# A change to a kernel

A Trainium2 kernel in raw Bass. Each change is traced through the code before it is run; then its result is given, and at the end why.

## The inputs

From the reference program:

~~~python
kernel_name = 'mk_metaformer_d2_conv_nchw256_r4_5c0ffc'
~~~

The reference program's inputs, by name, type and shape:

~~~text
x: float32 [4, 64, 56, 56]
L0_conv_conv1_w: float32 [16, 64]
L0_conv_bn_gamma: float32 [16]
L0_conv_bn_beta: float32 [16]
L0_conv_bn_mean: float32 [16]
L0_conv_bn_var: float32 [16]
L0_conv_conv2_w: float32 [196, 16]
L0_conv_conv2_b: float32 [196]
L0_ffn_gate_w: float32 [64, 16]
L0_ffn_gate_b: float32 [16]
L0_ffn_w1: float32 [16, 64, 128]
L0_ffn_w2: float32 [16, 64, 128]
L0_ffn_w3: float32 [16, 128, 64]
L1_conv_S1s: float32 [48, 64, 3, 3]
L1_conv_S2s: float32 [6, 72, 64]
L1_conv_U1s: float32 [6, 8, 64]
L1_conv_U2s: float32 [432, 64, 3, 3]
L1_conv_bias: float32 [64]
L1_ffn_U_i: float32 [64, 64]
L1_ffn_V_i: float32 [64, 64]
L1_ffn_b_i: float32 [64]
L1_ffn_U_f: float32 [64, 64]
L1_ffn_V_f: float32 [64, 64]
L1_ffn_b_f: float32 [64]
L1_ffn_U_c: float32 [64, 64]
L1_ffn_V_c: float32 [64, 64]
L1_ffn_b_c: float32 [64]
L1_ffn_U_o: float32 [64, 64]
L1_ffn_V_o: float32 [64, 64]
L1_ffn_b_o: float32 [64]
~~~

## The kernel

This version passes the check below. Parts that the changes do not touch are left out, as marked.

~~~python
# ... lines 1 to 5 stand in the diff
I32 = mybir.dt.int32
U32 = mybir.dt.uint32
ACT = mybir.ActivationFunctionType
ALU = mybir.AluOpType
AX = mybir.AxisListType
B, C, H, W = 4, 64, 56, 56
Q = B // 2
TOK = Q * W
K7, PAD7 = 7, 3
G, GC, CR = 4, 16, 16
E, HID = 16, 128
# ... lines 17 to 26 left out
LEAD = 4
LAG = 6
XN_ROWS = PAD7 + H + LEAD
N3_TOP = 5
N3_ROWS = N3_TOP + H + 3
X_ROWS = H + LEAD + 1
FIRST = LEAD + 4
# ... lines 34 to 63 stand in the diff
        def sb(name, shape, dt=F32):
            return ctx.enter_context(nc.sbuf_tensor(name, shape, dt))
# ... lines 66 to 69 left out
        X = sb("X", [128, X_ROWS, Q, W])
        XN = sb("XN", [128, XN_ROWS, Q, W + 2 * PAD7])
        N3 = sb("N3", [128, N3_ROWS, Q, W + 2])
        SL = sb("SL", [128, 4, Q, W])
        XC = sb("XC", [128, 4, Q, W])
        SQ = sb("SQ", [128, 4, Q, W])
        VE = sb("VE", [TOK, 4, 2])
        RS_Y = sb("RS_Y", [TOK, 4, 2])
        RSE = sb("RSE", [TOK, 4, 2, C])
        RSB = sb("RSB", [128, 4, Q, W])
        CST = sb("CST", [128, 4])
        XN2 = sb("XN2", [128, TOK])
        XN4 = sb("XN4", [128, TOK])
        XD2 = sb("XD2", [128, 2, TOK], F16)
        XD4 = sb("XD4", [128, 2, TOK], F16)
        X4S = sb("X4S", [128, 2 * TOK], F16)
        RES2A = sb("RES2A", [128, Q, W])
        RES2 = sb("RES2", [128, Q, W])
        RES3A = sb("RES3A", [128, Q, W])
        RES3 = sb("RES3", [128, Q, W])
        RES4A = sb("RES4A", [128, Q, W])
        RES4 = sb("RES4", [128, Q, W])
# ... lines 92 to 107 left out
        RED = sb("RED", [128, TOK], F16)
        ACC = sb("ACC", [128, 4 * TOK])
        PD = sb("PD", [128, 4 * TOK])
        PA = sb("PA", [128, 3 * TOK])
        STG = sb("STG", [128, 2, E, HID])
        WM = sb("WM", [128, 2, 2, E, HID], F16)
        W3 = sb("W3", [128, E, C])
        GW = sb("GW", [128, 2, E])
# ... lines 116 to 118 left out
        DP = sb("DP", [128, TOK], F16)
        DH = sb("DH", [2 * E, TOK], F16)
        XS = sb("XS", [128, 2 * TOK], F16)
        LG = sb("LG", [TOK, 2, E])
# ... lines 123 to 125 left out
        IXF = sb("IXF", [TOK, 2, 8])
        PT = sb("PT", [TOK, 2])
        PW = sb("PW", [TOK, 2, 2])
        DM = sb("DM", [TOK, 2, 2, E])
        IOTI = sb("IOTI", [TOK, E], I32)
        IOT = sb("IOT", [TOK, E])
        SI = sb("SI", [128, EG * 2 * TOK])
        VV = sb("VV", [128, EG * 2 * TOK])
        DBS = sb("DBS", [128, EG * 2 * TOK])
        HD = sb("HD", [128, 2, EG, 2, TOK])
# ... lines 136 to 160 left out
        ID = sb("ID", [128, 128])
        IDUP = sb("IDUP", [128, 2, 2, 128], F16)
        MEAN = sb("MEAN", [128, 128])
        MEAN2 = sb("MEAN2", [128, 2])
        GATES = [pb(f"GATES{k}") for k in range(2)]
        CT = pb("CT")
        TAPB = pb("TAPB")
        H1B = pb("H1B")
        H2B = pb("H2B")
        DB = pb("DB")
        YB = pb("YB")
# ... lines 172 to 175 left out
        REDF = TAPB[64:96, TOK:2 * TOK]
        YE, YC = YB[:, 0:TOK], YB[:, TOK:2 * TOK]
# ... lines 178 to 183 stand in the diff
         wm_hi, wm_lo, lead_mean, lead_xc, lead_sq, lead_var, lead_ve, lead_rs, lead_rsb, lead_rsc, lead_xn) = sems(
            "ld_x ld_rest ld_w ld_inv ld_exp set_pool set_act set_dve set_pe setup_step mean_set rep_set wc_set h_set "
            "wm_hi wm_lo lead_mean lead_xc lead_sq lead_var lead_ve lead_rs lead_rsb lead_rsc lead_xn")
# ... lines 187 to 194 stand in the diff
            "xs_done")
        (h1_done, si_done, h2_done, v_done, db_done, dbs_done, hd_done, hd7_done, w3_done) = expert_sems = sems(
            "h1_done si_done h2_done v_done db_done dbs_done hd_done hd7_done w3_done")
        (conv_done, slot3_done, slot2_done, res4a_done, res4_done) = row_sems = sems(
            "conv_done slot3_done slot2_done res4a_done res4_done")
        (dupx_done, x4_done, pre0_done, pre1_done, gates_done, step_in, o1_done, cell_done,
         t_done, rec_done, hd1_done, hd2_done, h_done, ocopy_done, oadd_done, ostored) = lstm_sems = sems(
            "dupx_done x4_done pre0_done pre1_done gates_done step_in o1_done cell_done "
            "t_done rec_done hd1_done hd2_done h_done ocopy_done oadd_done ostored")
# ... lines 204 to 210 stand in the diff
        ctx.enter_context(nc.allow_non_contiguous_dma(reason="small weights, transposed once"))
# ... lines 212 to 264 left out
        def window(row_j, i, j0, n):
            a = XN[:, row_j + i, :, j0:j0 + W]
            return bass.AP(a.tensor, a.offset, [a.ap[0], [1, n], a.ap[1], a.ap[2]])
# ... lines 268 to 274 stand in the diff
            pool.wait_ge(done, base + 1)
            for k in range(2):
                pool.tensor_tensor(RSE[:, 2 * k:2 * k + 2], RS_Y[:, 2 * k:2 * k + 2].unsqueeze(3).broadcast_to([TOK, 2, 2, C]),
                                   const(CONE, RSE[:, 2 * k:2 * k + 2]), ALU.mult).then_inc(done, 1)
        def out_half(pool, j, half):
            r = j - LAG
            ws = slice(half * HALF, (half + 1) * HALF)
            pool.wait_ge(h_done, 1 + r * W + (half + 1) * HALF)
            pool.wait_ge(ostored, 16 + 32 * r)
            for p in range(2):
                h = HIST[64 * p:64 * p + 64, ws, :].rearrange("z w (q p) -> z p q w", p=2)[:, p]
                pool.tensor_tensor(OUT[64 * p:64 * p + 64, :, ws], h,
                                   CST[64 * p:64 * p + 64, CHALF:CHALF + 1].unsqueeze(1).broadcast_to([64, Q, HALF]),
                                   ALU.mult).then_inc(ocopy_done, 1)
# ... lines 289 to 296 stand in the diff
            rsqrt_spread(pool, rs_step, 1 + RSN * j)
            pool.wait_ge(rsc_done, 1 + j + 1)
            pool.wait_ge(dup_done, 1 + j)
            pool.wait_ge(dupx_done, 1 + j)
# ... lines 301 to 304 left out
            pool.tensor_tensor(XN4[:, :].rearrange("z (q w) -> z q w", q=Q), XC[:, 3], RSB[:, 3], ALU.mult).then_inc(xn4_done, 1)
            x = 1 + XDN * j
            for k, (xd, xn) in enumerate(((XD2, XN2), (XD4, XN4))):
                s = 2 * k + 1
                pool.tensor_tensor(xd[:, 0].rearrange("z (q w) -> z q w", q=Q), XC[:, s], RSB[:, s], ALU.mult).then_inc(xd_step, 1)
# ... lines 310 to 325 stand in the diff
            pool.tensor_copy(RES2A[:, :, :], SL[:, 1]).then_inc(cp_step, 1)
            pool.tensor_copy(RES3A[:, :, :], SL[:, 2]).then_inc(cp_step, 1)
# ... lines 328 to 331 left out
            for xd, xn in ((XD2, XN2), (XD4, XN4)):
                pool.tensor_tensor(xd[:, 1], xn[:, :], xd[:, 0], ALU.subtract).then_inc(xd_step, 1)
            a = 1 + ACN * j
            for k in range(NG):
                if involution and k < NT:
# ... lines 337 to 389 stand in the diff
            pool.memset(W2T[:, :], 0.0).then_inc(set_pool, 1)
            pool.memset(BF[:, :, :], 0.0)
            pool.memset(GW[:, :, :], 0.0).then_inc(set_pool, 1)
# ... lines 393 to 424 left out
            pool.memset(N3[:, :, :, :], 0.0).then_inc(set_pool, 1)
            pool.wait_ge(lead_rsc, 2)
            pool.wait_ge(set_dve, 1)
# ... lines 428 to 498 stand in the diff
        def act_row(act, j, involution, lstm, experts, pre):
            for t in range(W):
# ... lines 501 to 513 left out
        def _(act):
# ... lines 515 to 536 left out
            with rows(act, LAG, H) as j:
                act_row(act, j, True, True, True, True)
# ... lines 539 to 585 stand in the diff
                        .then_inc(slot2_done, 1)
# ... lines 587 to 641 stand in the diff
            for t in range(W):
                if lstm:
# ... lines 644 to 773 left out
        def prefill(pe, c, k):
# ... lines 775 to 777 left out
            d, g = divmod(k - 3, 3)
# ... lines 779 to 792 stand in the diff
            for m in range(a, b):
                last = pe.matmul(TAPB[:, m * TOK:(m + 1) * TOK], WT[:, i * K7 + j0 + m].rearrange("z p g c -> z (p g c)"),
                                 RED[:, :], start=(m == 0), stop=True, skip_group_check=True)
            return last
# ... lines 797 to 807 left out
        def duplicate(pe, bank, xd):
            for p in range(2):
                for d in range(2):
                    last = pe.matmul(bank[:, p * TOK:(p + 1) * TOK], IDUP[:, d, p, :], xd[:, d, :],
# ... lines 812 to 868 stand in the diff
                    if k == 0:
                        pe.wait_ge(step_in, 1 + 2 * (j - LAG) * W)
# ... lines 871 to 898 stand in the diff
                        last = pe.matmul(DB[:, (2 * m + p) * TOK:(2 * m + p + 1) * TOK], SEL[:, p, EG * k + m, :], DP[:, :],
# ... lines 900 to 906 stand in the diff
                    if k == PRODUCTS - 1:
# ... lines 908 to 920 stand in the diff
                            pe.wait_ge(res4a_done, 1 + j + 1)
                        last = expert_out(pe, k, m, k == 0 and m == 0 and not pre)
# ... lines 923 to 952 stand in the diff
                    duplicate(pe, GATES[0], XD4).then_inc(dupx_done, 1)
# ... lines 954 to 966 left out
        def _(pe):
            pe.wait_ge(mean_set, 1)
            pe.wait_ge(ld_x, 16 * N_X)
# ... lines 970 to 979 stand in the diff
            pe.matmul(DB[0:96, 256:258], REP[0:CR, 0:96], BNS[:, :], start=True, stop=True, skip_group_check=True)
# ... lines 981 to 994 left out
            for k in range(9):
                bank, a = (H1B, C * k) if k < 8 else (H2B, 0)
# ... lines 997 to 1028 left out
~~~

## The check

Each version is built for the chip and then run in the instruction-level simulator with its race detector on. The run must end, and the outputs must be finite and agree with the reference within bounds. A version can fail by a data race, a semaphore race, a deadlock, NaN or inf, wrong values, a read of memory that it has not written, or a refusal by the build. The simulator fills memory that was never written with NaN and refuses most reads of bytes that still belong to an earlier tile.

## Change 1, to the kernel above

~~~diff
--- before.py
+++ after.py
@@ -1,5 +1,6 @@
 import concourse.bass as bass
 from concourse import mybir
+from collections import namedtuple
 from contextlib import ExitStack
 F32 = mybir.dt.float32
 F16 = mybir.dt.float16
@@ -34,30 +35,40 @@
 EG = 2
 NG = E // EG
 NT = K7
-MEAN_AT, XC_AT, SQ_AT, VAR_AT, VE_AT, RSB_AT, RSC_AT = (0, 1), (1, 2), 3, (4, 5), 6, (10, 11), 12
-CONV1_AT, RELU_AT, RED_AT = 2, (4, 5), 7
-EX0, EXP = 12, 5
-H1_AT = [EX0 + EXP * k for k in range(NG)]
-SI_AT = [s + 1 for s in H1_AT]
-H2_AT = [s + 1 for s in H1_AT]
-DB_AT = [s + 2 for s in H1_AT]
-VV_AT = [(s + 2, s + 3) for s in H1_AT]
-DBS_AT = [s + 4 for s in H1_AT[:-1]] + [H1_AT[-1] + 3]
-W3_AT = [(s + 8, s + 9) for s in H1_AT[:-1]] + [(H1_AT[-1] + 5, H1_AT[-1] + 6)]
-TAPA_AT = [s + 3 for s in H1_AT[:NT]]
-TAPD_AT = [(s + 4, s + 5) for s in H1_AT[:NT]]
-PROD_AT = [(s + 4, s + 5) for s in H1_AT[:NT]]
-CONV_AT = [2, 6, 7, 14, 19, 24, 29, 34, 39]
-LOGIT_AT, LG_AT, MAX_AT, IDX_AT, NM_AT, TANH_AT, PW_AT = 16, 18, 23, 28, 24, 27, 29
-GAT_AT, IXF_AT, DM_AT, DT_AT, DP_AT, DPLO_AT = 0, 3, ((4, 5), (6, 8)), (8, 9), 10, 11
-DUPX_AT, X4_AT = 44, 47
-DUP_AT, XS_AT = 54, 55
-OUT3_AT, OUT2_AT = 54, 53
+Places = namedtuple("Places", """MEAN MEAN_ORDER XC SQ VAR VE RSB RSC CONV1 RELU RED H1 SI H2 DB VV DBS HD W3 TAPA PA TAPD PROD CONV
+LOGIT LG MAX IDX NM TANH PW GAT IXF DM DT DP DPLO DUPX X4 DUP XS OUT3 OUT2 PRE0""")
+def main_places():
+    s = [12 + 5 * k for k in range(NG)]
+    return Places(
+        MEAN=(0, 1), MEAN_ORDER=(0, 1), XC=(1, 2), SQ=3, VAR=(4, 5), VE=6, RSB=(10, 11), RSC=12,
+        CONV1=2, RELU=(4, 5), RED=7,
+        H1=s, SI=[t + 1 for t in s], H2=[t + 1 for t in s], DB=[t + 2 for t in s], VV=[(t + 2, t + 3) for t in s],
+        DBS=[t + 4 for t in s[:-1]] + [s[-1] + 3], HD=[],
+        W3=[(t + 8, t + 9) for t in s[:-1]] + [(s[-1] + 5, s[-1] + 6)],
+        TAPA=[t + 3 for t in s[:NT]], PA=[], TAPD=[(t + 4, t + 5) for t in s[:NT]], PROD=[(t + 4, t + 5) for t in s[:NT]],
+        CONV=[2, 6, 7, 14, 19, 24, 29, 34, 39],
+        LOGIT=16, LG=18, MAX=23, IDX=28, NM=24, TANH=27, PW=29,
+        GAT=0, IXF=3, DM=((4, 5), (6, 8)), DT=(8, 9), DP=10, DPLO=11, DUPX=44, X4=47, DUP=54, XS=55, OUT3=54, OUT2=53,
+        PRE0={51: (0, 1, 2), 52: (3, 4), 53: (5, 6), 54: (7, 8)})
+def head_places():
+    s = [12 + 5 * k for k in range(NG)]
+    return Places(
+        MEAN=(2, 6), MEAN_ORDER=(1, 0), XC=(4, 7), SQ=8, VAR=(15, 15), VE=16, RSB=(27, 27), RSC=28,
+        CONV1=0, RELU=(1, 1), RED=2,
+        H1=[3] + [t + 2 for t in s[:-1]], SI=[4] + [t + 3 for t in s[:-1]], H2=[7] + [t + 3 for t in s[:-1]],
+        DB=s, VV=[(t + 1, t + 1) for t in s], DBS=[], HD=[t + 3 for t in s],
+        W3=[(t + 5, t + 6) for t in s[:-1]] + [(s[-1] + 5, s[-1] + 5)],
+        TAPA=[5] + [t + 4 for t in s[:NT - 1]], PA=[6] + s[1:NT], TAPD=[(t + 1, t + 1) for t in s[:NT]],
+        PROD=[(t + 2, t + 2) for t in s[:NT]],
+        CONV=[13, 15, 20, 25, 30, 35, 42, 45, 48],
+        LOGIT=41, LG=46, MAX=47, IDX=49, NM=48, TANH=50, PW=51,
+        GAT=0, IXF=0, DM=((0, 0), (0, 0)), DT=(1, 1), DP=2, DPLO=3, DUPX=50, X4=51, DUP=53, XS=54, OUT3=54, OUT2=54,
+        PRE0={55: tuple(range(9))})
 OUT_FREE_AT = (13, 48)
 PRODUCTS = 3 + 2 * 3
 PRE1_AT = {3: (0, 1, 2, 3, 4), 6: (5, 6, 7, 8)}
-PRE0_AT = {51: (0, 1, 2), 52: (3, 4), 53: (5, 6), 54: (7, 8)}
 SLOT = (2, 0, 1)
+MAIN, HEAD = main_places(), head_places()
 def build_program(nc, x, conv1_w, bn_gamma, bn_beta, bn_mean, bn_var, conv2_w, conv2_b, gate_w, gate_b,
                   w1, w2, w3, S1s, S2s, U1s, U2s, conv_bias, U_i, V_i, b_i, U_c, V_c, b_c, U_o, V_o, b_o, out):
     with ExitStack() as ctx:
@@ -178,6 +189,16 @@
         LOGITS = YB[0:TOK, 2 * TOK:2 * TOK + 2 * E]
         DT = TAPB[0:2 * E, 0:TOK]
         X4D = GATES[0][:, 0:2 * TOK]
+        def means(lstm):
+            return ((H1B, H2B) if lstm else GATES)
+        def variance(lstm):
+            return H2B[0:TOK, 0:8] if lstm else CT[0:TOK, 128:136]
+        def spread(lstm):
+            return DB if lstm else GATES[1]
+        def logits(lstm):
+            return LOGITS if lstm else CT[0:TOK, 144:144 + 2 * E]
+        def dispatch(lstm):
+            return DT if lstm else YB[0:2 * E, 256:256 + TOK]
         def sems(names):
             return [sem(n) for n in names.split()]
         (ld_x, ld_rest, ld_w, ld_inv, ld_exp, set_pool, set_act, set_dve, set_pe, setup_step, mean_set, rep_set, wc_set, h_set,
@@ -187,8 +208,8 @@
         (mean_done, xc_done, sq_done, var_done, ve_done, rs_step, rsb_done, rsc_done, xn_done, xn4_done, xd_step, cp_ready, cp_step) = \
             norm_sems = sems(
             "mean_done xc_done sq_done var_done ve_done rs_step rsb_done rsc_done xn_done xn4_done xd_step cp_ready cp_step")
-        (conv1_done, relu_done, redlo_done, tapa_done, cpa_done, tapd_done, prod_done, acc_step, slot1_done) = inv_sems = sems(
-            "conv1_done relu_done redlo_done tapa_done cpa_done tapd_done prod_done acc_step slot1_done")
+        (conv1_done, relu_done, redlo_done, tapa_done, cpa_done, pa_done, tapd_done, prod_done, acc_step, slot1_done) = inv_sems = sems(
+            "conv1_done relu_done redlo_done tapa_done cpa_done pa_done tapd_done prod_done acc_step slot1_done")
         (logit_done, gat_ready, gat_step, nm_done, tanh_done, pw_done, ixf_done, dm_done, dT_done, dp_step, dup_done,
          xs_done) = gate_sems = sems(
             "logit_done gat_ready gat_step nm_done tanh_done pw_done ixf_done dm_done dT_done dp_step dup_done "
@@ -204,7 +225,7 @@
         counted = norm_sems + inv_sems + gate_sems + expert_sems + row_sems + lstm_sems
         E_SKIP, C_SKIP = 2, 4
         left_out = {h1_done: E_SKIP * NG, si_done: E_SKIP * NG, h2_done: E_SKIP * NG, v_done: E_SKIP * NG * 2,
-                    db_done: E_SKIP * NG, dbs_done: E_SKIP * NG, hd_done: E_SKIP * NG, hd7_done: E_SKIP, w3_done: E_SKIP * NG,
+                    db_done: E_SKIP * NG, dbs_done: LAG * NG, cpa_done: LAG * NT, hd_done: E_SKIP * NG, hd7_done: E_SKIP, w3_done: E_SKIP * NG,
                     conv_done: C_SKIP, slot3_done: C_SKIP, dupx_done: C_SKIP, x4_done: C_SKIP,
                     pre0_done: C_SKIP}
         N_X = 2 * Q
@@ -268,7 +289,7 @@
         RSN = 3
         CPN = 4
         XDN = 4
-        ACN = 3 * NT + 1
+        ACN = 2 * NT + 1
         GAT = 3
         def rsqrt_spread(pool, done, base):
             pool.tensor_tensor(RS_Y[:, :, :], VE[:, :, :], const(CMHALF, VE[:, :, :]), ALU.pow).then_inc(done, 1)
@@ -289,8 +310,70 @@
             pool.wait_ge(ocopy_done, 1 + 4 * r + 2 * half + 2)
             pool.tensor_tensor(OUT[:, :, ws], OUT[:, :, ws], RES4[:, :, ws], ALU.add).then_inc(oadd_done, 1)
         def acc(k):
-            return 3 * k - 1 if k else 0
-        def pool_row(pool, j, involution, lstm, experts):
+            return 2 * k - 1 if k else 0
+        def accumulate(pool, j, k):
+            a = 1 + ACN * j + acc(k)
+            pool.wait_ge(pa_done, 1 + NT * j + k + 1)
+            if k == 0:
+                pool.wait_ge(prod_done, 1 + 2 * NT * j + 2)
+            else:
+                pool.wait_ge(acc_step, a)
+            pool.tensor_tensor(ACC[:, 0:3 * TOK], ACC[:, 0:3 * TOK], PA[:, :], ALU.add).then_inc(acc_step, 1)
+            if k:
+                pool.wait_ge(prod_done, 1 + 2 * NT * j + 2 * k + 2)
+                pool.wait_ge(acc_step, a + 1)
+                pool.tensor_tensor(ACC[:, :], ACC[:, :], PD[:, :], ALU.add).then_inc(acc_step, 1)
+        def slot1(pool, j):
+            n = 1 + ACN * j + 2 * NT - 1
+            pool.wait_ge(acc_step, n)
+            pool.tensor_tensor(ACC[:, 0:2 * TOK], ACC[:, 0:2 * TOK], ACC[:, 2 * TOK:4 * TOK], ALU.add).then_inc(acc_step, 1)
+            pool.wait_ge(acc_step, n + 1)
+            pool.tensor_tensor(ACC[:, 0:TOK], ACC[:, 0:TOK], ACC[:, TOK:2 * TOK], ALU.add).then_inc(acc_step, 1)
+            pool.wait_ge(acc_step, n + 2)
+            pool.wait_ge(cp_step, 1 + CPN * j + 4)
+            pool.tensor_tensor(SL[:, 1], ACC[:, 0:TOK].rearrange("z (q w) -> z q w", q=Q), X[:, j, :, :],
+                               ALU.add).then_inc(slot1_done, 1)
+        def pool_head_row(pool, j):
+            pool.wait_ge(slot1_done, 1 + j)
+            pool.wait_ge(slot2_done, 1 + j)
+            pool.wait_ge(slot3_done, 1 + j)
+            pool.wait_ge(cp_step, 1 + CPN * j)
+            pool.sem_inc(cp_ready, 1)
+            pool.tensor_copy(RES2[:, :, :], RES2A[:, :, :]).then_inc(cp_step, 1)
+            pool.tensor_copy(RES3[:, :, :], RES3A[:, :, :]).then_inc(cp_step, 1)
+            pool.wait_ge(cp_step, 1 + CPN * j + 2)
+            pool.sem_inc(cp_ready, 1)
+            pool.tensor_copy(RES4A[:, :, :], SL[:, 3]).then_inc(res4a_done, 1)
+            pool.tensor_copy(RES2A[:, :, :], SL[:, 1]).then_inc(cp_step, 1)
+            pool.tensor_copy(RES3A[:, :, :], SL[:, 2]).then_inc(cp_step, 1)
+            accumulate(pool, j, 0)
+            accumulate(pool, j, 1)
+            pool.wait_ge(ve_done, 1 + 2 * j + 2)
+            pool.wait_ge(rsb_done, 1 + j)
+            pool.wait_ge(rs_step, 1 + RSN * j)
+            rsqrt_spread(pool, rs_step, 1 + RSN * j)
+            accumulate(pool, j, 2)
+            pool.tensor_copy(SL[:, 0], X[:, j + (LEAD + 1), :, :])
+            accumulate(pool, j, 3)
+            pool.wait_ge(rsc_done, 1 + j + 1)
+            pool.wait_ge(dup_done, 1 + j)
+            pool.wait_ge(dupx_done, 1 + j)
+            pool.tensor_tensor(XN[:, j + (LEAD + PAD7), :, PAD7:PAD7 + W], XC[:, 0], RSB[:, 0], ALU.mult)
+            pool.tensor_tensor(XN2[:, :].rearrange("z (q w) -> z q w", q=Q), XC[:, 1], RSB[:, 1], ALU.mult)
+            pool.tensor_tensor(N3[:, j + (N3_TOP - 3), :, 1:1 + W], XC[:, 2], RSB[:, 2], ALU.mult).then_inc(xn_done, 1)
+            pool.tensor_tensor(XN4[:, :].rearrange("z (q w) -> z q w", q=Q), XC[:, 3], RSB[:, 3], ALU.mult).then_inc(xn4_done, 1)
+            accumulate(pool, j, 4)
+            for k, xd in enumerate((XD2, XD4)):
+                pool.tensor_tensor(xd[:, 0].rearrange("z (q w) -> z q w", q=Q), XC[:, 2 * k + 1], RSB[:, 2 * k + 1],
+                                   ALU.mult).then_inc(xd_step, 1)
+            accumulate(pool, j, 5)
+            pool.wait_ge(xn4_done, 1 + j + 1)
+            pool.wait_ge(xd_step, 1 + XDN * j + 2)
+            for xd, xn in ((XD2, XN2), (XD4, XN4)):
+                pool.tensor_tensor(xd[:, 1], xn[:, :], xd[:, 0], ALU.subtract).then_inc(xd_step, 1)
+            accumulate(pool, j, 6)
+            slot1(pool, j)
+        def pool_row(pool, j, involution):
             pool.wait_ge(ve_done, 1 + 2 * j + 2)
             pool.wait_ge(rsb_done, 1 + j)
             pool.wait_ge(rs_step, 1 + RSN * j)
@@ -310,16 +393,13 @@
             pool.wait_ge(slot2_done, 1 + j)
             pool.wait_ge(slot3_done, 1 + j)
             pool.wait_ge(cp_step, 1 + CPN * j)
-            if lstm:
-                pool.wait_ge(res4a_done, 1 + j)
-                pool.wait_ge(oadd_done, 1 + 2 * (j - LAG))
+            pool.wait_ge(res4a_done, 1 + j)
+            pool.wait_ge(oadd_done, 1 + 2 * (j - LAG))
             pool.sem_inc(cp_ready, 1)
-            if lstm:
-                pool.tensor_copy(RES4[:, :, :], RES4A[:, :, :]).then_inc(res4_done, 1)
+            pool.tensor_copy(RES4[:, :, :], RES4A[:, :, :]).then_inc(res4_done, 1)
             pool.tensor_copy(RES2[:, :, :], RES2A[:, :, :]).then_inc(cp_step, 1)
             pool.tensor_copy(RES3[:, :, :], RES3A[:, :, :]).then_inc(cp_step, 1)
-            if lstm:
-                pool.wait_ge(res4_done, 1 + j - LAG + 1)
+            pool.wait_ge(res4_done, 1 + j - LAG + 1)
             pool.wait_ge(cp_step, 1 + CPN * j + 2)
             pool.sem_inc(cp_ready, 1)
             pool.tensor_copy(RES4A[:, :, :], SL[:, 3]).then_inc(res4a_done, 1)
@@ -337,53 +417,35 @@
                     pool.wait_ge(cpa_done, 1 + NT * j + k + 1)
                     pool.tensor_tensor(PA[:, :].rearrange("z (k q w) -> z k q w", k=3, q=Q),
                                        PA[:, :].rearrange("z (k q w) -> z k q w", k=3, q=Q), window(j, k, 4, 3),
-                                       ALU.mult).then_inc(acc_step, 1)
-                if experts:
-                    pool.wait_ge(v_done, 1 + 2 * NG * j + 2 * k + (2 if k < NG - 1 else 1))
-                    pool.wait_ge(dbs_done, 1 + NG * j + k + 1)
-                    pool.wait_ge(w3_done, NG * j + k)
-                    if k < NG - 1:
-                        pool.tensor_tensor(HD[:, k % 2].rearrange("z e p n -> z (e p n)"), VV[:, :], DBS[:, :],
-                                           ALU.mult).then_inc(hd_done, 1)
-                    else:
-                        for m, done in enumerate((hd7_done, hd_done)):
-                            s = slice(2 * TOK * m, 2 * TOK * (m + 1))
-                            if m:
-                                pool.wait_ge(v_done, 1 + 2 * NG * j + 2 * k + 2)
-                            pool.tensor_tensor(HD[:, k % 2, m].rearrange("z p n -> z (p n)"), VV[:, s], DBS[:, s],
-                                               ALU.mult).then_inc(done, 1)
+                                       ALU.mult).then_inc(pa_done, 1)
+                pool.wait_ge(v_done, 1 + 2 * NG * j + 2 * k + (2 if k < NG - 1 else 1))
+                pool.wait_ge(dbs_done, 1 + NG * j + k + 1)
+                pool.wait_ge(w3_done, NG * j + k)
+                if k < NG - 1:
+                    pool.tensor_tensor(HD[:, k % 2].rearrange("z e p n -> z (e p n)"), VV[:, :], DBS[:, :],
+                                       ALU.mult).then_inc(hd_done, 1)
+                else:
+                    for m, done in enumerate((hd7_done, hd_done)):
+                        s = slice(2 * TOK * m, 2 * TOK * (m + 1))
+                        if m:
+                            pool.wait_ge(v_done, 1 + 2 * NG * j + 2 * k + 2)
+                        pool.tensor_tensor(HD[:, k % 2, m].rearrange("z p n -> z (p n)"), VV[:, s], DBS[:, s],
+                                           ALU.mult).then_inc(done, 1)
                 if involution and k < NT:
-                    n = acc(k)
-                    if k == 0:
-                        pool.wait_ge(prod_done, 1 + 2 * NT * j + 2)
-                    pool.wait_ge(acc_step, a + n + 1)
-                    pool.tensor_tensor(ACC[:, 0:3 * TOK], ACC[:, 0:3 * TOK], PA[:, :], ALU.add).then_inc(acc_step, 1)
-                    if k:
-                        pool.wait_ge(prod_done, 1 + 2 * NT * j + 2 * k + 2)
-                        pool.wait_ge(acc_step, a + n + 2)
-                        pool.tensor_tensor(ACC[:, :], ACC[:, :], PD[:, :], ALU.add).then_inc(acc_step, 1)
-                if lstm and k == 3:
+                    accumulate(pool, j, k)
+                if k == 3:
                     if involution:
                         pool.wait_ge(acc_step, a + acc(k + 1))
                     pool.wait_ge(hd_done, 1 + NG * j + k + 1)
                     out_half(pool, j, 0)
             if involution:
-                n = a + 3 * NT - 1
-                pool.wait_ge(acc_step, n)
-                pool.tensor_tensor(ACC[:, 0:2 * TOK], ACC[:, 0:2 * TOK], ACC[:, 2 * TOK:4 * TOK], ALU.add).then_inc(acc_step, 1)
-                pool.wait_ge(acc_step, n + 1)
-                pool.tensor_tensor(ACC[:, 0:TOK], ACC[:, 0:TOK], ACC[:, TOK:2 * TOK], ALU.add).then_inc(acc_step, 1)
-                pool.wait_ge(acc_step, n + 2)
-                pool.wait_ge(cp_step, 1 + CPN * j + 4)
-                pool.tensor_tensor(SL[:, 1], ACC[:, 0:TOK].rearrange("z (q w) -> z q w", q=Q), X[:, j, :, :],
-                                   ALU.add).then_inc(slot1_done, 1)
+                slot1(pool, j)
             else:
                 pool.wait_ge(cp_step, 1 + CPN * j + 4)
                 pool.tensor_tensor(SL[:, 1], CST[:, CZERO:CZERO + 1].unsqueeze(1).broadcast_to([128, Q, W]),
                                    CST[:, CZERO:CZERO + 1].unsqueeze(1).broadcast_to([128, Q, W]), ALU.mult).then_inc(slot1_done, 1)
-            if lstm:
-                pool.wait_ge(slot1_done, 1 + j + 1)
-                out_half(pool, j, 1)
+            pool.wait_ge(slot1_done, 1 + j + 1)
+            out_half(pool, j, 1)
         @block.gpsimd
         def _(pool):
             pool.memset(W1C[:, :, :, :], 0.0).then_inc(set_pool, 1)
@@ -428,71 +490,73 @@
             for i in range(LEAD):
                 pool.tensor_tensor(XN[:, i + PAD7, :, PAD7:PAD7 + W], XC[:, i], RSB[:, i], ALU.mult).then_inc(lead_xn, 1)
             with rows(pool, 0, 2) as j:
-                pool_row(pool, j, True, False, False)
+                pool_head_row(pool, j)
             pool.wait_ge(ld_rest, 16 * N_X)
             with rows(pool, 2, LAG) as j:
-                pool_row(pool, j, True, False, True)
+                pool_head_row(pool, j)
             with rows(pool, LAG, H) as j:
-                pool_row(pool, j, True, True, True)
+                pool_row(pool, j, True)
             with rows(pool, H, H + LAG) as j:
-                pool_row(pool, j, False, True, True)
+                pool_row(pool, j, False)
         def act_fill(act, j, t, involution, lstm, experts, pre):
-            if t == SQ_AT:
+            P = MAIN if lstm else HEAD
+            if t == P.SQ:
                 act.wait_ge(xc_done, 1 + 2 * j + 2)
                 act.activation(SQ[:, :, :, :], XC[:, :, :, :], ACT.Square).then_inc(sq_done, 1)
-            if t == VE_AT:
+            if t == P.VE:
                 act.wait_ge(var_done, 1 + j + 1)
                 act.wait_ge(rs_step, 1 + RSN * j)
-                vb = H2B[0:TOK, 0:8].rearrange("z (s p) -> z s p", s=4)
+                vb = variance(lstm).rearrange("z (s p) -> z s p", s=4)
                 for k, eps in ((0, LN_C_EPS), (1, LN_T_EPS)):
                     act.activation(VE[:, k:4:2], vb[:, k:4:2], ACT.Copy, bias=eps).then_inc(ve_done, 1)
-            if t == RSC_AT:
+            if t == P.RSC:
                 act.wait_ge(rsb_done, 1 + j + 1)
                 act.wait_ge(xn4_done, 1 + j)
-                act.activation(RSB[:, :, :, :].rearrange("z s q w -> z (s q w)"), DB[:, 0:4 * TOK], ACT.Copy).then_inc(rsc_done, 1)
+                act.activation(RSB[:, :, :, :].rearrange("z s q w -> z (s q w)"), spread(lstm)[:, 0:4 * TOK], ACT.Copy)\
+                    .then_inc(rsc_done, 1)
             if involution:
-                if t == RELU_AT[0]:
+                if t == P.RELU[0]:
                     act.wait_ge(conv1_done, 1 + j + 1)
                     act.wait_ge(redlo_done, 1 + j)
                     act.activation(RED[0:96, :], TAPB[0:96, 0:TOK], ACT.Relu, scale=BN[0:96, 0:1], bias=BN[0:96, 1:2])\
                         .then_inc(relu_done, 1)
-                if t == RELU_AT[1]:
+                if t == P.RELU[1]:
                     act.activation(REDF, TAPB[64:96, 0:TOK], ACT.Relu, scale=BN[64:96, 0:1], bias=BN[64:96, 1:2])\
                         .then_inc(relu_done, 1)
-                if t in TAPA_AT:
-                    k = TAPA_AT.index(t)
+                if lstm and t in P.TAPA:
+                    k = P.TAPA.index(t)
                     act.wait_ge(tapa_done, 1 + NT * j + k + 1)
-                    act.wait_ge(acc_step, 1 + ACN * j + (acc(k - 1) + 2 if k else 0))
+                    act.wait_ge(acc_step, 1 + ACN * j + (acc(k - 1) + 1 if k else 0))
                     act.activation(PA[:, :], TAPB[:, 0:3 * TOK], ACT.Copy).then_inc(cpa_done, 1)
-            if t == NM_AT:
+            if t == P.NM:
                 act.wait_ge(gat_step, 1 + GAT * j + 2)
                 act.activation(NMX[:, :], MX[:, :, 1], ACT.Copy, scale=-0.5).then_inc(nm_done, 1)
-            if t == TANH_AT:
+            if t == P.TANH:
                 act.wait_ge(nm_done, 1 + j + 1)
                 for p in range(2):
                     act.activation(PT[:, p:p + 1], MX[:, p, 0:1], ACT.Tanh, scale=0.5, bias=NMX[:, p:p + 1]).then_inc(tanh_done, 1)
-            if t == PW_AT:
+            if t == P.PW:
                 act.wait_ge(tanh_done, 1 + 2 * j + 2)
                 act.wait_ge(dm_done, 1 + 2 * j + 2)
                 for m, v in ((0, 0.5), (1, -0.5)):
                     act.activation(PW[:, :, m], PT[:, :], ACT.Copy, scale=v, bias=0.5).then_inc(pw_done, 1)
-            if t == DP_AT:
+            if t == P.DP:
                 act.wait_ge(dT_done, 1 + j + 1)
                 for dst in (DP, DH):
-                    act.activation(dst[0:2 * E, :], DT, ACT.Copy).then_inc(dp_step, 1)
-            if t == XS_AT:
+                    act.activation(dst[0:2 * E, :], dispatch(lstm), ACT.Copy).then_inc(dp_step, 1)
+            if t == P.XS:
                 act.wait_ge(dup_done, 1 + j + 1)
                 act.activation(XS[:, :], H1B[:, 0:2 * TOK], ACT.Copy).then_inc(xs_done, 1)
-            if pre and t == X4_AT:
+            if pre and t == P.X4:
                 act.wait_ge(dupx_done, 1 + j + 1)
                 act.activation(X4S[:, :], X4D[:, :], ACT.Copy).then_inc(x4_done, 1)
-            if experts and t in SI_AT:
-                k = SI_AT.index(t)
+            if experts and t in P.SI:
+                k = P.SI.index(t)
                 act.wait_ge(h1_done, 1 + NG * j + k + 1)
                 act.wait_ge(v_done, 1 + 2 * NG * j + 2 * k)
                 act.activation(SI[:, :], H1B[:, 0:EG * 2 * TOK], ACT.Silu, scale=1 / WSCALE).then_inc(si_done, 1)
-            if experts and t in DBS_AT:
-                k = DBS_AT.index(t)
+            if experts and lstm and t in P.DBS:
+                k = P.DBS.index(t)
                 act.wait_ge(db_done, 1 + NG * j + k + 1)
                 act.wait_ge(hd_done, 1 + NG * j + k)
                 act.activation(DBS[:, :], DB[:, 0:EG * 2 * TOK], ACT.Copy).then_inc(dbs_done, 1)
@@ -539,47 +603,67 @@
             with rows(act, H, H + LAG) as j:
                 act_row(act, j, False, True, True, True)
         def dve_fill(dve, j, t, involution, lstm, experts, pre):
-            for k in range(2):
-                if t == XC_AT[k]:
+            P = MAIN if lstm else HEAD
+            for n, k in enumerate(P.MEAN_ORDER):
+                if t == P.XC[n]:
                     s = slice(2 * k, 2 * k + 2)
-                    dve.wait_ge(mean_done, 1 + 2 * j + k + 1)
+                    dve.wait_ge(mean_done, 1 + 2 * j + n + 1)
                     dve.tensor_tensor(XC[:, s].rearrange("z s q w -> z (s q w)"), SL[:, s].rearrange("z s q w -> z (s q w)"),
-                                      (H1B, H2B)[k][:, 0:2 * TOK], ALU.subtract).then_inc(xc_done, 1)
-            if involution and t == RED_AT:
+                                      means(lstm)[k][:, 0:2 * TOK], ALU.subtract).then_inc(xc_done, 1)
+            if involution and t == P.RED:
                 dve.wait_ge(relu_done, 1 + 2 * j + 2)
                 dve.tensor_tensor(RED[64:96, :], REDF, RED[64:96, :], ALU.subtract).then_inc(redlo_done, 1)
+            if t in P.PA:
+                k = P.PA.index(t)
+                dve.wait_ge(tapa_done, 1 + NT * j + k + 1)
+                dve.wait_ge(acc_step, 1 + ACN * j + (acc(k - 1) + 1 if k else 0))
+                dve.tensor_tensor(PA[:, :].rearrange("z (k q w) -> z k q w", k=3, q=Q),
+                                  TAPB[:, 0:3 * TOK].rearrange("z (k q w) -> z k q w", k=3, q=Q), window(j, k, 4, 3),
+                                  ALU.mult).then_inc(pa_done, 1)
             if experts:
                 for h in range(2):
-                    if t in [v[h] for v in VV_AT]:
-                        k = [v[h] for v in VV_AT].index(t)
+                    if t in [v[h] for v in P.VV]:
+                        k = [v[h] for v in P.VV].index(t)
                         s = slice(2 * TOK * h, 2 * TOK * (h + 1))
                         if h == 0:
                             dve.wait_ge(db_done, 1 + NG * j + k + 1)
                         dve.tensor_tensor(VV[:, s], SI[:, s], H2B[:, s], ALU.mult).then_inc(v_done, 1)
             if involution:
                 for h in range(2):
-                    if t in [v[h] for v in PROD_AT]:
-                        k = [v[h] for v in PROD_AT].index(t)
+                    if t in [v[h] for v in P.PROD]:
+                        k = [v[h] for v in P.PROD].index(t)
                         s = slice(2 * TOK * h, 2 * TOK * (h + 1))
-                        dve.wait_ge(tapd_done, 1 + 2 * NT * j + 2 * k + h + 1)
+                        dve.wait_ge(tapd_done, 1 + 2 * NT * j + 2 * k + (h + 1 if lstm else 2))
                         dve.tensor_tensor((PD if k else ACC)[:, s].rearrange("z (k q w) -> z k q w", k=2, q=Q),
                                           TAPB[:, s].rearrange("z (k q w) -> z k q w", k=2, q=Q), window(j, k, 2 * h, 2),
                                           ALU.mult).then_inc(prod_done, 1)
-            gating(dve, j, t)
-            if t == DPLO_AT:
+            if experts and t in P.HD:
+                k = P.HD.index(t)
+                dve.wait_ge(v_done, 1 + 2 * NG * j + 2 * k + 2)
+                dve.wait_ge(w3_done, NG * j + k)
+                if k < NG - 1:
+                    dve.tensor_tensor(HD[:, k % 2].rearrange("z e p n -> z (e p n)"), VV[:, :], DB[:, 0:EG * 2 * TOK],
+                                      ALU.mult).then_inc(hd_done, 1)
+                else:
+                    for m, done in enumerate((hd7_done, hd_done)):
+                        s = slice(2 * TOK * m, 2 * TOK * (m + 1))
+                        dve.tensor_tensor(HD[:, k % 2, m].rearrange("z p n -> z (p n)"), VV[:, s], DB[:, s],
+                                          ALU.mult).then_inc(done, 1)
+            gating(dve, j, t, P, lstm)
+            if t == P.DPLO:
                 dve.wait_ge(dp_step, 1 + 3 * j + 2)
-                dve.tensor_tensor(DP[32:64, :], DT, DH[:, :], ALU.subtract).then_inc(dp_step, 1)
+                dve.tensor_tensor(DP[32:64, :], dispatch(lstm), DH[:, :], ALU.subtract).then_inc(dp_step, 1)
             if lstm and t == OUT_FREE_AT[0]:
                 dve.wait_ge(ocopy_done, 1 + 4 * (j - LAG))
                 dve.sem_inc(gat_ready, 1)
             if lstm and t == OUT_FREE_AT[1]:
                 dve.wait_ge(ocopy_done, 1 + 4 * (j - LAG) + 2)
                 dve.sem_inc(gat_ready, 1)
-            if pre and t == OUT3_AT:
+            if pre and t == P.OUT3:
                 dve.wait_ge(w3_done, 1 + NG * (j + 1))
                 dve.scalar_tensor_tensor(out=SL[:, 3], in0=YC.rearrange("z (q w) -> z q w", q=Q), scalar=CB[:, 0:1],
                                          in1=RES3[:, :, :], op0=ALU.add, op1=ALU.add).then_inc(slot3_done, 1)
-            if t == OUT2_AT:
+            if t == P.OUT2:
                 if experts:
                     dve.wait_ge(w3_done, 1 + NG * (j + 1))
                     dve.tensor_tensor(SL[:, 2], RES2[:, :, :], YE.rearrange("z (q w) -> z q w", q=Q), ALU.add)\
@@ -587,55 +671,58 @@
                 else:
                     dve.wait_ge(cp_step, 1 + CPN * j + 4)
                     dve.tensor_copy(SL[:, 2], RES2[:, :, :]).then_inc(slot2_done, 1)
-        def gating(dve, j, t):
+        def gating(dve, j, t, P, lstm):
             a = 1 + GAT * j
-            if t == GAT_AT:
+            if t == P.GAT:
                 dve.wait_ge(pw_done, 1 + 2 * j)
                 dve.wait_ge(dT_done, 1 + j)
                 dve.wait_ge(gat_step, a)
                 dve.sem_inc(gat_ready, 1)
-            if t == IXF_AT:
+            if t == P.IXF:
                 dve.tensor_copy(IXF[:, :, 0:2], IX[:, :, 0:2]).then_inc(ixf_done, 1)
             for p in range(2):
                 for m in range(2):
-                    if t == DM_AT[p][m]:
+                    if t == P.DM[p][m]:
                         if p == 0 and m == 0:
                             dve.wait_ge(ixf_done, 1 + j + 1)
                         last = dve.tensor_scalar(DM[:, m, p, :], IOT[:, :], IXF[:, p, m:m + 1], PW[:, p, m:m + 1],
                                                  ALU.is_equal, ALU.mult)
                         if p == 1:
                             last.then_inc(dm_done, 1)
-            if t == LG_AT:
+            if t == P.LG:
                 dve.wait_ge(logit_done, 1 + j + 1)
                 dve.tensor_tensor(LG[:, :, :].rearrange("z p e -> z (p e)"), GBB[:, :, :].rearrange("z p e -> z (p e)"),
-                                  LOGITS, ALU.add).then_inc(gat_step, 1)
-            if t == MAX_AT:
+                                  logits(lstm), ALU.add).then_inc(gat_step, 1)
+            if t == P.MAX:
                 dve.wait_ge(gat_step, a + 1)
                 dve.wait_ge(tanh_done, 1 + 2 * j)
                 dve.sem_inc(gat_ready, 1)
                 for p in range(2):
                     last = dve.max(MX[:, p, :], LG[:, p, :])
                 last.then_inc(gat_step, 1)
-            if t == IDX_AT:
+            if t == P.IDX:
                 dve.wait_ge(gat_step, a + 2)
                 dve.sem_inc(gat_ready, 1)
                 for p in range(2):
                     last = dve.max_index(IX[:, p, :], MX[:, p, :], LG[:, p, :])
                 last.then_inc(gat_step, 1)
         def fill_registers(dve, j, t, involution, lstm, experts):
-            if lstm and t < W - 1:
+            P = MAIN if lstm else HEAD
+            if not lstm:
+                return
+            if t < W - 1:
                 n = (j - LAG) * W + t + 1
                 dve.to_reg(1 + n + 1)
                 dve.to_reg(1 + 2 * n + 2)
-            if t == DM_AT[0][0]:
+            if t == P.DM[0][0]:
                 dve.to_reg(1 + j + 1)
-            if t == RED_AT:
+            if t == P.RED:
                 dve.to_reg(1 + 2 * j + 2)
             for k in range(NG):
-                if experts and t == VV_AT[k][0]:
+                if experts and t == P.VV[k][0]:
                     dve.to_reg(1 + NG * j + k + 1)
-                if involution and k < NT and t in PROD_AT[k]:
-                    h = PROD_AT[k].index(t)
+                if involution and k < NT and t in P.PROD[k]:
+                    h = P.PROD[k].index(t)
                     dve.to_reg(1 + 2 * NT * j + 2 * k + h + 1)
                     dve.to_reg(window(j, k, 2 * h, 2).offset)
         def dve_row(dve, j, involution, lstm, experts, pre):
@@ -779,14 +866,14 @@
             xs = X4S[:, :].rearrange("z (p q w) -> z p q w", p=2, q=Q)[:, :, :, c * HALF:(c + 1) * HALF]
             return pe.matmul(GATES[c][:, SLOT[g] * TOK:(SLOT[g] + 1) * TOK].rearrange("z (q p t) -> z p q t", q=Q, p=2),
                              UX[:, d, g].rearrange("z m c -> z (m c)"), xs, start=False, stop=False, skip_group_check=True)
-        def variances(pe, a, b):
+        def variances(pe, bank, a, b):
             for k in range(a, b):
-                last = pe.matmul(H2B[0:TOK, 2 * k:2 * k + 2], SQ[:, k].rearrange("z q w -> z (q w)"), MEAN2[:, :],
+                last = pe.matmul(bank[:, 2 * k:2 * k + 2], SQ[:, k].rearrange("z q w -> z (q w)"), MEAN2[:, :],
                                  start=True, stop=True, skip_group_check=True)
             return last
-        def spread_rs(pe, a, b):
+        def spread_rs(pe, bank, a, b):
             for k in range(a, b):
-                last = pe.matmul(DB[:, k * TOK:(k + 1) * TOK], RSE[:, k].rearrange("z p c -> z (p c)"),
+                last = pe.matmul(bank[:, k * TOK:(k + 1) * TOK], RSE[:, k].rearrange("z p c -> z (p c)"),
                                  ID[0:TOK, 0:TOK], start=True, stop=True, skip_group_check=True)
             return last
         def taps(pe, i, j0, a, b):
@@ -812,57 +899,65 @@
                                      start=(p == 0 and d == 0), stop=(d == 1), skip_group_check=True)
             return last
         def pe_fill(pe, j, t, involution, lstm, experts, pre):
-            for k in range(2):
-                if t == MEAN_AT[k]:
-                    if k == 0:
-                        pe.wait_ge(slot1_done, 1 + j)
+            P = MAIN if lstm else HEAD
+            for n, k in enumerate(P.MEAN_ORDER):
+                if t == P.MEAN[n]:
+                    if n == 0:
                         pe.wait_ge(xs_done, 1 + j)
                         pe.wait_ge(xn4_done, 1 + j)
                         pe.wait_ge(sq_done, 1 + j)
+                    if k == 0:
+                        pe.wait_ge(slot1_done, 1 + j)
+                        if not lstm:
+                            pe.wait_ge(x4_done, 1 + j)
                     else:
                         pe.wait_ge(slot2_done, 1 + j)
                         pe.wait_ge(slot3_done, 1 + j)
-                    pe.matmul((H1B, H2B)[k][:, 0:2 * TOK], MEAN[:, :], SL[:, 2 * k:2 * k + 2].rearrange("z s q w -> z (s q w)"),
+                    pe.matmul(means(lstm)[k][:, 0:2 * TOK], MEAN[:, :], SL[:, 2 * k:2 * k + 2].rearrange("z s q w -> z (s q w)"),
                               start=True, stop=True, skip_group_check=True).then_inc(mean_done, 1)
             if involution:
-                if t == CONV1_AT:
+                if t == P.CONV1:
                     pe.wait_ge(prod_done, 1 + 2 * NT * j)
                     pe.matmul(TAPB[0:96, 0:TOK], W1C[:, :, :, :].rearrange("z r p o -> z (r p o)"),
                               XN[:, j + PAD7, :, PAD7:PAD7 + W], start=True, stop=True).then_inc(conv1_done, 1)
-                if t in TAPA_AT:
-                    k = TAPA_AT.index(t)
+                if t in P.TAPA:
+                    k = P.TAPA.index(t)
                     if k == 0:
                         pe.wait_ge(redlo_done, 1 + j + 1)
-                        pe.wait_ge(dp_step, 1 + 3 * j + 3)
+                        if lstm:
+                            pe.wait_ge(dp_step, 1 + 3 * j + 3)
                     else:
                         pe.wait_ge(prod_done, 1 + 2 * NT * j + 2 * k)
                     taps(pe, k, 4, 0, 3).then_inc(tapa_done, 1)
-                if t in [v[0] for v in TAPD_AT]:
-                    k = [v[0] for v in TAPD_AT].index(t)
-                    pe.wait_ge(cpa_done, 1 + NT * j + k + 1)
+                if t in [v[0] for v in P.TAPD]:
+                    k = [v[0] for v in P.TAPD].index(t)
+                    pe.wait_ge(cpa_done if lstm else pa_done, 1 + NT * j + k + 1)
                     if k > 1:
-                        pe.wait_ge(acc_step, 1 + ACN * j + acc(k - 1) + 3)
+                        pe.wait_ge(acc_step, 1 + ACN * j + acc(k - 1) + 2)
                     taps(pe, k, 0, 0, 3).then_inc(tapd_done, 1)
+                    if not lstm:
+                        taps(pe, k, 0, 3, 4).then_inc(tapd_done, 1)
             for k in range(2):
-                if t == VAR_AT[k]:
+                if t == P.VAR[k]:
                     if k == 0:
                         pe.wait_ge(sq_done, 1 + j + 1)
-                    last = variances(pe, 2 * k, 2 * k + 2)
+                    last = variances(pe, variance(lstm), 2 * k, 2 * k + 2)
                     if k == 1:
                         last.then_inc(var_done, 1)
             for k in range(2):
-                if t == RSB_AT[k]:
+                if t == P.RSB[k]:
                     if k == 0:
                         pe.wait_ge(rs_step, 1 + RSN * j + 3)
-                        pe.wait_ge(dbs_done, 1 + NG * j)
-                    last = spread_rs(pe, 2 * k, 2 * k + 2)
+                        if lstm:
+                            pe.wait_ge(dbs_done, 1 + NG * j)
+                    last = spread_rs(pe, spread(lstm), 2 * k, 2 * k + 2)
                     if k == 1:
                         last.then_inc(rsb_done, 1)
-            if t == LOGIT_AT:
+            if t == P.LOGIT:
                 pe.wait_ge(xn_done, 1 + j + 1)
                 if not pre:
                     pe.wait_ge(slot2_done, 1 + j)
-                pe.matmul(LOGITS, XN2[:, :], GW[:, :, :].rearrange("z p e -> z (p e)"), start=not pre, stop=True,
+                pe.matmul(logits(lstm), XN2[:, :], GW[:, :, :].rearrange("z p e -> z (p e)"), start=not lstm or not pre, stop=True,
                           skip_group_check=True).then_inc(logit_done, 1)
             if lstm:
                 for k in PRE1_AT.get(t, ()):
@@ -871,28 +966,29 @@
                     last = prefill(pe, 1, k)
                     if k == PRODUCTS - 1:
                         last.then_inc(pre1_done, 1)
-            if experts and t in H1_AT:
-                k = H1_AT.index(t)
+            if experts and t in P.H1:
+                k = P.H1.index(t)
                 pe.wait_ge(si_done, 1 + NG * j + k)
-                if k == 0:
+                if k == 0 and lstm:
                     pe.wait_ge(xc_done, 1 + 2 * j + 2)
                 expert_in(pe, H1B, 0, k).then_inc(h1_done, 1)
-            if involution and t in [v[1] for v in TAPD_AT]:
-                k = [v[1] for v in TAPD_AT].index(t)
+            if involution and lstm and t in [v[1] for v in P.TAPD]:
+                k = [v[1] for v in P.TAPD].index(t)
                 pe.wait_ge(prod_done, 1 + 2 * NT * j + 2 * k + 1)
                 taps(pe, k, 0, 3, 4).then_inc(tapd_done, 1)
-            if experts and t in H2_AT:
-                k = H2_AT.index(t)
-                if k == 0:
+            if experts and t in P.H2:
+                k = P.H2.index(t)
+                if k == 0 and lstm:
                     pe.wait_ge(ve_done, 1 + 2 * j + 2)
                 pe.wait_ge(v_done, 1 + 2 * NG * j + 2 * k)
                 expert_in(pe, H2B, 1, k).then_inc(h2_done, 1)
-            if experts and t in DB_AT:
-                k = DB_AT.index(t)
+            if experts and t in P.DB:
+                k = P.DB.index(t)
                 pe.wait_ge(hd_done, 1 + NG * j + k)
                 pe.wait_ge(si_done, 1 + NG * j + k + 1)
                 if k == 0:
-                    pe.wait_ge(rsc_done, 1 + j + 1)
+                    if lstm:
+                        pe.wait_ge(rsc_done, 1 + j + 1)
                     pe.wait_ge(dp_step, 1 + 3 * j + 3)
                 for m in range(EG):
                     for p in range(2):
@@ -900,7 +996,7 @@
                                          start=(m == 0 and p == 0), stop=True, skip_group_check=True)
                 last.then_inc(db_done, 1)
             if pre:
-                for k in PRE0_AT.get(t, ()):
+                for k in P.PRE0.get(t, ()):
                     if k == 0:
                         pe.wait_ge(x4_done, 1 + j + 1)
                     last = prefill(pe, 0, k)
@@ -908,13 +1004,13 @@
                         last.then_inc(pre0_done, 1)
             if experts:
                 for m in range(EG):
-                    if t in [v[m] for v in W3_AT]:
-                        k = [v[m] for v in W3_AT].index(t)
+                    if t in [v[m] for v in P.W3]:
+                        k = [v[m] for v in P.W3].index(t)
                         if m == 0 and k < NG - 1:
                             pe.wait_ge(hd_done, 1 + NG * j + k + 1)
                         if k == NG - 1:
                             pe.wait_ge((hd7_done, hd_done)[m], (1 + j + 1, 1 + NG * (j + 1))[m])
-                        if m == 0 and k == 0:
+                        if m == 0 and k == 0 and lstm:
                             pe.wait_ge(gat_step, 1 + GAT * j + 1)
                         if m == 1 and k == NG - 1:
                             pe.wait_ge(cp_step, 1 + CPN * j + 4)
@@ -923,30 +1019,30 @@
                         if m == EG - 1:
                             last.then_inc(w3_done, 1)
             for k in range(9):
-                if pre and t == CONV_AT[k]:
+                if pre and t == P.CONV[k]:
                     di, dj = divmod(k, 3)
-                    if k and CONV_AT[k - 1] <= LG_AT < CONV_AT[k]:
+                    if lstm and k and P.CONV[k - 1] <= P.LG < P.CONV[k]:
                         pe.wait_ge(gat_step, 1 + GAT * j + 1)
                     last = pe.matmul(YC, WC[:, k, :], N3[:, j + (N3_TOP - 5 + di), :, dj:dj + W],
                                      start=(k == 0), stop=(k == 8), skip_group_check=True)
                     if k == 8:
                         last.then_inc(conv_done, 1)
             for m in range(2):
-                if t == DT_AT[m]:
+                if t == P.DT[m]:
                     pe.wait_ge(dm_done, 1 + 2 * j + m + 1)
-                    if involution and m == 0:
+                    if involution and lstm and m == 0:
                         pe.wait_ge(redlo_done, 1 + j + 1)
-                    last = pe.matmul(DT, DM[:, m].rearrange("z p e -> z (p e)"), ID[0:TOK, 0:TOK], start=(m == 0),
+                    last = pe.matmul(dispatch(lstm), DM[:, m].rearrange("z p e -> z (p e)"), ID[0:TOK, 0:TOK], start=(m == 0),
                                      stop=(m == 1), skip_group_check=True)
                     if m == 1:
                         last.then_inc(dT_done, 1)
-            if t == DUP_AT:
+            if t == P.DUP:
                 if experts:
                     pe.wait_ge(si_done, 1 + NG * (j + 1))
                 pe.wait_ge(xd_step, 1 + 4 * j + 4)
                 duplicate(pe, H1B, XD2).then_inc(dup_done, 1)
             if pre:
-                if t == DUPX_AT:
+                if t == P.DUPX:
                     pe.wait_ge(xd_step, 1 + 4 * j + 4)
                     if lstm:
                         pe.wait_ge(step_in, 1 + 2 * ((j - LAG) * W + HALF))
@@ -970,10 +1066,10 @@
             pe.matmul(H1B[:, 0:4 * TOK], MEAN[:, :], X[:, 0:LEAD].rearrange("z s q w -> z (s q w)"), start=True, stop=True)\
                 .then_inc(lead_mean, 1)
             pe.wait_ge(lead_sq, 1)
-            variances(pe, 0, LEAD).then_inc(lead_var, 1)
+            variances(pe, variance(True), 0, LEAD).then_inc(lead_var, 1)
             pe.wait_ge(set_pool, 6)
             pe.wait_ge(lead_rs, RSN)
-            spread_rs(pe, 0, LEAD).then_inc(lead_rsb, 1)
+            spread_rs(pe, spread(True), 0, LEAD).then_inc(lead_rsb, 1)
             pe.wait_ge(rep_set, 1)
             pe.wait_ge(lead_rsc, 2)
             pe.matmul(DB[:, 0:G * K7 * K7], REP[:, :], W2T[:, :], start=True, stop=True, skip_group_check=True)
~~~

### Trace

1. Hunks in order.
 - Imports and constants: the `*_AT` names become `Places` tuples, MAIN for LSTM rows and HEAD for rows before LAG=6.
 - Bank choosers: in head rows the means go to GATES[0]/GATES[1], variance to CT[0:112,128:136], spread to GATES[1], logits to CT[0:112,144:176], dispatch to YB[0:32,256:368].
 - Semaphores: `pa_done` is added; `dbs_done` and `cpa_done` get left_out values LAG*NG=48 and LAG*NT=42; ACN goes from 22 to 15.
 - Pool: `accumulate`, `slot1` and `pool_head_row` are new; `pool_row` is main only.
 - ACT: cpa and dbs copies run only under lstm; VE, RSC and DP read the chosen banks.
 - DVE: it gains PA (TAPB*window) and HD (VV*DB) in head rows; XC follows MEAN_ORDER; `fill_registers` returns early in the head.
 - PE: banks, places and waits are conditional; head TAPD issues both parts at once.

2. Place tables. All 46 fields are given in both constructors. Head H1 = 3,14,19,...,44; SI = 4,15,...,45; H2 = 7,15,20,...,45; DB = 12,17,...,47; VV = 13,...,48; HD = 15,...,50; W3 = (17,18),...,(47,48),(52,52). Head TAPA = 5,16,...,41; PA = 6,17,...,42; TAPD = 13,...,43; PROD = 14,...,44. Lengths are 8 and 7, and every `index(t)` is unique.

3. acc_step counts. Per row there are 7 PA adds, 6 PD adds and 2 folds = 15 = `2 * NT + 1`. acc(k)=2k-1: 0,1,3,...,11. `slot1` waits 1+15j+13, which is all thirteen adds. The main out_half wait `a + acc(4)` = a+7 = 1+2+2+2. Counts agree.

4. Is PA overwritten while Pool still adds it? DVE PA k waits `acc(k - 1) + 1`: for k=1 that is 1, for k=6 it is 10 (acc(5)=9, plus its PA add). For k=0 it is the previous row's full 15. In main, ACT waits the same value before rewriting PA. Pool's in-place multiply now raises pa_done, and `accumulate` waits `pa_done` k+1. For PD, TAPD k>1 waits acc(k-1)+2, the PD add of k-1. ACC at k=0 is written after PE passed `slot1_done, 1 + j` at t=6, ahead of TAPD at t=13. No overwrite remains.

5. Can Pool's new order stall the row?
 - Pool: copies, acc 0, acc 1, rsqrt, acc 2, SL0, acc 3, XN group, acc 4, xd, acc 5, lows, acc 6, slot1.
 - Acc 1 needs PROD 1 (DVE t=19), whose PA 1 (t=17) needs only acc 0's first add, which needs PROD 0 (t=14).
 - Rsqrt needs VE at ACT t=16, from VAR at PE t=15, from SQ t=8, from XC t=7. PE's RSB wait is at t=27.
 - TAPD 2 (t=23) needs acc 1 only. PA 3 (t=27) and TAPD 3 (t=28) need acc 2.
 - RSC is at t=28, before PA 5 at t=37 needs acc 4. LOGIT at 41 needs xn after acc 3 (PROD 3 at 29). DUPX at 50 needs acc 5 (PROD 5 at 39).
 Each dependency points backward in t. Row j=0 runs on the base value 1; rows 1 to 5 repeat it with larger offsets.

6. Experts chain in the head. SI k=1 (t=15) waits v_done 2k from VV 0 (t=13). DB 1 (t=17) waits hd_done from HD 0 (t=15). HD k waits v_done 2k+2, closing the DVE read after write, and `w3_done, NG * j + k`, i.e. group k-2 finished, so the two HD slots are safe. For k=7, DB is 47, HD 50, W3 52. DB's PSUM read by DVE ends before hd_done, and PE writes DB only after that. At the first main row the spread into DB waits dbs_done 49, already given by left_out; the last head reads are nevertheless closed by W3 7, which waited hd_done 1+8*6.

7. Are the increments of hd_done and pa_done by two engines a semaphore race? DVE raises them in rows <6, Pool later. Pool's first main HD waits on v_done from DVE work issued after all head HDs, and `accumulate` in row 5 waited all pa_done increments. The two groups are ordered.

8. GATES in head. MEAN k=1 (t=2) writes GATES[1]; the last reader was ACT RSC of the previous row, before xn4_done, which PE waits. Spread at 27 follows rs_step, which follows XC. MEAN k=0 (t=6) writes GATES[0] after `x4_done, 1 + j`; that closes ACT's X4D read, and C_SKIP=4 covers j up to 4. In row 5, MEAN overwrites row 4's prefill; is it needed? PRE0 is issued again at t=55 of row 5, after x4_done, so the first LSTM row sees fresh gates. DUPX in GATES[0] comes after XC through xd_step.

9. CT: variance at t=15, ACT reads at 16; the logits write at 41 waits xn_done, behind Pool's ve_done wait. DVE reads logits at 46; next row's variance follows PE's dm_done wait from DVE t=0. `start=not lstm or not pre` makes the head logits overwrite. How the LSTM fills CT in row 6 is in left-out lines.

10. YB: dispatch opens with start=True at t=1, clearing bits of the bank in quadrant 0. Is a group open there? The last W3 was t=52 and the conv closed at 48; the DVE reads at 54 precede the DM ops, and PE waits dm_done. ACT and DVE read dispatch at t=2 and 3; conv start at 13 follows DB 0 at 12, which waits dp_step +3. Rows 0 and 1 have no YB expert writes. For pre rows the conv at 13 clears bits before W3 at 17; for rows 2 and 3 W3's own start does so. No collision.

11. H1B, H2B: head H1 at t=3 drops the xc_done wait, as means are elsewhere; xs_done was waited at t=2. H2 at 7 drops ve_done but waits v_done. In TAPB, the dropped dp_step wait matches dispatch having left; redlo_done stays before TAPA 0.

12. Moved reads and writes. Conv rows k=6..8 read N3 row j+2, written this row; they sit at 42,45,48, after LOGIT's xn_done wait at 41. XN row j+7 is written while windows read up to j+6. SL[:,0] is rewritten after ve_done, so after XC read it. SL[:,1] in slot1 waits cp_step 4. RES2 is rewritten after slot2_done. XN2's last reader is ahead of dup_done.

13. Gating at t=0: IXF, then DM after ixf_done, with pw_done 1+2j and gat_step a from the previous row; PW is at ACT 51, IDX at 49. IX and PW for row 0 are set in left-out lines.

14. Operand rules: DVE PA and HD each take one PSUM and one SBUF input and write fp32 SBUF, within the one-PSUM-input limit the Trainium skill's PSUM page states. Pool touches no PSUM in the new code.

15. Forecast: every traced chain closes. The riskiest new access is the head mean in GATES[0] over X4D, closed by `pe.wait_ge(x4_done, 1 + j)`; next is dispatch in YB, closed by the dp_step wait at DB 0. What remains open is unprinted setup use of CT and GATES. A pass is expected.

Verdict before the run: it passes the check (chance of passing: 77 in 100).

### Result

The version passed the check. It also gave the right result on a Trainium2 chip.

## Why change 1 passed

A near version failed with a data race:

~~~text
PsumBankConflict: PSUM bank conflict (core 0): DVE READ(TAPB) and the earlier PE WRITE(TAPB) both use PSUM bank 3, partitions 0-31, and nothing orders them: the earlier instruction is PE instruction #24 and engine DVE is only synchronized with PE instructions through #23.
Prior Instruction I-6894 :  PE Matmult out=[dt.float32@TAPB_set+336:[[512, 128], [1, 112]]] in=[dt.float16@RED_set:[[112, 128], [1, 112]], dt.float16@WT_set+384:[[6272, 128], [1, 128]]] start_tensor_calc=False stop_tensor_calc=True tile_size=(128, 128) tile_position=(0, 0)  update:S[tapd_done]++1
[cut]
~~~

From that version to this one:

~~~diff
--- before.py
+++ after.py
@@ -634,5 +634,5 @@
                         k = [v[h] for v in P.PROD].index(t)
                         s = slice(2 * TOK * h, 2 * TOK * (h + 1))
-                        dve.wait_ge(tapd_done, 1 + 2 * NT * j + 2 * k + h + 1)
+                        dve.wait_ge(tapd_done, 1 + 2 * NT * j + 2 * k + (h + 1 if lstm else 2))
                         dve.tensor_tensor((PD if k else ACC)[:, s].rearrange("z (k q w) -> z k q w", k=2, q=Q),
                                           TAPB[:, s].rearrange("z (k q w) -> z k q w", k=2, q=Q), window(j, k, 2 * h, 2),
~~~

The easiest place to break is the head-row product read of TAPB. In head rows PE issues `taps(pe, k, 0, 0, 3)` and directly after it `taps(pe, k, 0, 3, 4)`, each raising `tapd_done`. In LSTM rows the fourth tap instead waits `prod_done, 1 + 2 * NT * j + 2 * k + 1`, so the first product is finished before PE writes the bank again. Head rows have no such wait.

The first product reads only `TAPB[:, s]` for columns 0 to 223. The fourth tap writes columns 336 to 447. The bytes differ, the bank does not.

The line that keeps this right is `2 * k + (h + 1 if lstm else 2)`: in the head, product h=0 already waits for both increments.

The near version waited `h + 1`, so 1 for h=0. Its message names exactly this: PE write `TAPB_set+336` (3 × 112) with `update:S[tapd_done]++1`, DVE read of TAPB, bank 3, DVE synchronized only through #23 while the write is #24. The near and passing versions differ in that one wait.

The deciding rule is one bank, two engines, no order. The message applies it, and the Trainium skill's PSUM page says the same of disjoint columns and of the chip. The near version on a chip: not run.

The trace in hindsight. The forecast was right, but no step reached the decisive place. Step 1 notes "head TAPD issues both parts at once"; steps 4 and 5 follow PA, PD and stalls, and none tests the product's `tapd_done` count against the fourth tap.

Step 2, "All 46 fields are given": `Places` has 44.

Steps 9 and 13 leave the LSTM use of CT and the setup of IX and PW to left-out lines. The pass settles those doubts, and step 15's over CT and GATES setup, for this run.

To carry over. When a change issues two matmuls to one PSUM bank back to back that a consumer's progress used to separate, check that the first read on the other engine waits for the last of them, even where its columns are already complete.
